# A change to a kernel

A Trainium2 kernel in raw Bass. Each change is traced through the code before it is run; then its result is given, and at the end why.

## The inputs

From the reference program:

~~~python
kernel_name = 'mk_flamingo_gated_d1_seqx_r8_ede1b4'
~~~

The reference program's inputs, by name, type and shape:

~~~text
x: float32 [8, 256, 128]
ctx_1024: float32 [8, 256, 128]
g_xattn: float32 [1]
g_ffn: float32 [1]
L0_ffn_gate_w: float32 [16, 128]
L0_ffn_gate_b: float32 [16]
L0_ffn_We1: float32 [16, 128, 64]
L0_ffn_be1: float32 [16, 64]
L0_ffn_We2: float32 [16, 64, 128]
L0_ffn_be2: float32 [16, 128]
L0_ffn_We3: float32 [16, 128, 64]
L0_ffn_be3: float32 [16, 64]
L0_ffn_ws1: float32 [128, 128]
L0_ffn_bs1: float32 [128]
L0_ffn_ws2: float32 [128, 128]
L0_ffn_bs2: float32 [128]
L0_ffn_ws3: float32 [128, 128]
L0_ffn_bs3: float32 [128]
~~~

## The kernel

This version passes the check below. Parts that the changes do not touch are left out, as marked.

~~~python
from contextlib import ExitStack
import numpy as np
import concourse.bass as bass
from concourse import mybir
F32 = mybir.dt.float32
F32R = mybir.dt.float32r
BF16 = mybir.dt.bfloat16
ALU = mybir.AluOpType
ACT = mybir.ActivationFunctionType
AX_X = mybir.AxisListType.X
P = 128
B, SEQ, D = 8, 256, 128
TPB = SEQ // P
TILES = B * TPB
H = 16
DH = D // H
UPB = 4
HPU = H // UPB
HALVES = 2
HPH = H // HALVES
QUAD = 32
BANK = 512
UNITS = B * UPB
EPS = 1e-5
MASKED = -1e30
ROWS = 64
QK = 6 * DH
R_SLOPE = QK
R_MAX = QK + 3
K_S = QK + 3
K_ST = QK + 5
E, GROUPS, TOPK = 16, 4, 2
INTER = 64
EPC = P // INTER
RCH = E // EPC
CH = RCH + 1
KEEP_GROUPS = 2
CHOOSE_STEPS = 24
POOL_NORM = 5
WARM_UP = 20
SLOTS = 3
NB1 = 2 * CH + 1
C_ID, C_MASK, C_SLOPE, C_POS, C_E, C_LOWER = 0, P, 2 * P, 2 * P + 3 * H, 2 * P + 3 * H + TPB, 2 * P + 3 * H + TPB + E
C_END = C_LOWER + GROUPS * GROUPS
def to_bfloat16(v):
    bits = v.view(np.uint32)
    return ((bits + 0x7FFF + ((bits >> 16) & 1)) & np.uint32(0xFFFF0000)).view(np.float32)
# ... lines 48 to 53 left out
    for part in range(3):
# ... lines 55 to 66 left out
def program(nc, x, ctx_in, g_xattn, g_ffn, gate_w, gate_b, We1, be1, We2, be2, We3, be3,
            ws1, bs1, ws2, bs2, ws3, bs3, const_in, spread_in, out):
    ctx = ExitStack()
    with ctx:
        def sb(name, shape, dt=F32):
            return ctx.enter_context(nc.sbuf_tensor(name, shape, dt))
        def sem(name):
            return ctx.enter_context(nc.semaphore(name))
# ... lines 75 to 79 left out
        xs = sb("xs", [P, TILES, D])
# ... lines 81 to 84 left out
        minus_half = sb("minus_half", [P, TILES])
# ... lines 86 to 110 left out
        w13l = sb("w13l", [P, 2, CH, P], F32R)
        w2 = sb("w2", [P, CH, D])
        be2f = sb("be2f", [3 * E, D])
        be2r = sb("be2r", [3 * E, D], F32R)
        spreadf = sb("spreadf", [2 * E, RCH * P])
        spreadr = sb("spreadr", [2 * E, RCH * P], F32R)
        stats2 = sb("stats2", [P, TILES, 6])
        mv2 = sb("mv2", [P, TILES, 2])
        var2 = sb("var2", [P, TILES])
        rstd2 = sb("rstd2", [P, TILES])
        xh = sb("xh", [P, TILES, D])
        xTh = sb("xTh", [P, B * SEQ], F32R)
        xTl = sb("xTl", [P, B * SEQ], F32R)
        logT = sb("logT", [E, 2, SEQ])
# ... lines 125 to 140 left out
        def psum(name, banks=1):
            return ctx.enter_context(nc.psum_tensor(name, [P, banks, BANK], F32))
        bank_t, bank_t2, bank_s, bank_st, bank_av, bank_ot = (
            psum("bank_t"), psum("bank_t2"), psum("bank_s", 2), psum("bank_st", 2), psum("bank_av"), psum("bank_ot"))
# ... lines 145 to 170 left out
        pool_passed, dve_passed, pe_passed = sem("pool_passed"), sem("dve_passed"), sem("pe_passed")
# ... lines 172 to 179 left out
        q2_ready = sem("q2_ready")
        st_done = sem("st_done")
# ... lines 182 to 185 left out
        ot_done = sem("ot_done")
        recip_done = sem("recip_done")
        o_read = sem("o_read")
        x1_ready = sem("x1_ready")
        stat2_done, aggr2_done, var2_ready = sem("stat2_done"), sem("aggr2_done"), sem("var2_ready")
        rstd2_ready = sem("rstd2_ready")
        wt_done = sem("wt_done")
        gw_hi, gw_ready = sem("gw_hi"), sem("gw_ready")
        w_hi, w_ready = sem("w_hi"), sem("w_ready")
        be2_hi, be2_ready = sem("be2_hi"), sem("be2_ready")
        small_ready = sem("small_ready")
        xh_ready = sem("xh_ready")
        xt_done = sem("xt_done")
# ... lines 199 to 224 left out
        def wait(eng, s, value):
            if not (isinstance(value, int) and value <= 0):
                eng.wait_ge(s, value)
        def back(b, j, steps, per):
            return b + (j - steps) // per, (j - steps) % per
        def exists(b):
            return not isinstance(b, int) or 0 <= b < B
        def batches(eng, body):
            body(0)
            with eng.Fori(0, (B - 2) // 2) as pair:
                body(2 * pair + 1)
                body(2 * pair + 2)
            body(B - 1)
            body(B)
        block = ctx.enter_context(nc.Block())
        @block.sync
        def _(sp):
            sp.dma_start(xs[:, 0:TPB, :], x_v[:, 0:TPB, :]).then_inc(x0_in, 16)
            sp.dma_start(cs[:, 0:TPB, :], c_v[:, 0:TPB, :]).then_inc(c0_in, 16)
            sp.dma_start(xs[:, TPB:TILES, :], x_v[:, TPB:TILES, :]).then_inc(xr_in, 16)
# ... lines 245 to 267 left out
        def _(pool):
            g = nc.gpsimd
            def parts(b, half, src, rest, cat, places, step, built):
# ... lines 271 to 274 left out
                def at(first, stride, copies):
                    return rows[:, :, first:first + stride * (copies - 1) + 1:stride, :]
                def copy(where, value):
                    return g.tensor_scalar(at(*where), value.unsqueeze(2).to_broadcast(
                        [P, TPB * HPH, where[2], DH]), 1.0, 1.0, ALU.mult, ALU.mult)
                n = 3 * (HALVES * b + half)
                copy(high, v).then_inc(step, 1)
                pool.wait_ge(step, n + 1)
                g.tensor_tensor(rest[:, :, :], v, rows[:, :, high[0], :], ALU.subtract).then_inc(step, 1)
                pool.wait_ge(step, n + 2).then_inc(pool_passed, 1)
                copy(middle, rest[:, :, :]).then_inc(step, 1)
                pool.wait_ge(step, n + 3)
                g.tensor_tensor(rows[:, :, low, :], rest[:, :, :], rows[:, :, middle[0], :],
                                ALU.subtract).then_inc(built, 1)
            def build_q(b, half):
                if not isinstance(b, int) or b > 0:
                    pool.wait_ge(t2_done, UPB * (b - 1) + 2 * half + 2).then_inc(pool_passed, 1)
                pool.wait_ge(qhat_ready, b + 1).then_inc(pool_passed, 1)
                parts(b, half, qhat, qrest, qcat, ((0, 1, 3), (3, 1, 2), 5), q_step, q_built)
            def build_k(b, half):
                if not isinstance(b, int) or b > 0:
                    pool.wait_ge(t_done, UPB * (b - 1) + 2 * half + 2).then_inc(pool_passed, 1)
                pool.wait_ge(kin_ready, b + 1).then_inc(pool_passed, 1)
                parts(b, half, kin, krest, kcat, ((1, 2, 3), (2, 2, 2), 0), k_step, k_built)
            def power(b):
                pool.wait_ge(var_ready, b + 1)
                wait(pool, qhat_ready, b)
                g.tensor_tensor(rstd[:, :], var8[:, :], minus_half[:, 0:TPB], ALU.pow).then_inc(rstd_ready, 1)
            pool.wait_ge(half_set, 1)
            build_k(0, 0)
            power(0)
            build_q(0, 0)
            build_k(0, 1)
            def low_weights(m):
                pool.wait_ge(w_hi, m + 1)
                g.tensor_tensor(w13l[:, m, :, :], w13[:, m, :, :], w13h[:, m, :, :].bitcast(F32),
                                ALU.subtract).then_inc(w_ready, 1)
            def low_biases():
                low = slice(2 * E, 3 * E)
                pool.wait_ge(be2_hi, 1)
                pool.wait_ge(w_ready, 2)
                g.tensor_tensor(be2r[low, :], be2f[low, :], be2r[low, :].bitcast(F32),
                                ALU.subtract).then_inc(be2_ready, 1)
                pool.wait_ge(be2_ready, 1)
            def power2(b):
                part = slice(TPB * b, TPB * (b + 1))
                pool.wait_ge(var2_ready, b + 1)
                g.tensor_tensor(rstd2[:, part], var2[:, part], minus_half[:, part], ALU.pow).then_inc(rstd2_ready, 1)
            def normalise(b):
                pool.wait_ge(rstd2_ready, b + 1)
                for t in range(TPB * b, TPB * (b + 1)):
                    last = g.tensor_scalar(xh[:, t, :], xs[:, t, :], mv2[:, t, 0:1], rstd2[:, t:t + 1],
                                           ALU.subtract, ALU.mult)
                last.then_inc(xh_ready, 1)
            def body(b):
                for j in range(UPB):
                    if isinstance(b, int) and b == B - 1:
                        if j == 1:
                            low_weights(0)
                        if j == 2:
                            low_weights(1)
                        if j == 3:
                            low_biases()
                    if j == 0 and exists(b):
                        build_q(b, 1)
                        if exists(b + 1):
                            power(b + 1)
                    if j == 1 and exists(b + 1):
                        build_k(b + 1, 0)
                    if j == 2 and exists(b + 1):
                        build_q(b + 1, 0)
                    if j == 3 and exists(b + 1):
                        build_k(b + 1, 1)
            batches(pool, body)
            for b in range(B):
                power2(b)
                if b < POOL_NORM:
                    normalise(b)
            def experts(b):
                for k in range(RCH):
                    if not exists(b):
                        continue
                    slot = k % SLOTS
                    pool.wait_ge(u_done, CH * b + k + 1)
                    pool.wait_ge(spread_out, RCH * b + k + 1)
                    wait(pool, w2_done, CH * b + k - SLOTS + 1)
                    g.tensor_tensor(hid[:, slot, :], u[:, slot, :], spreadc[:, slot, :], ALU.mult).then_inc(hid_done, 1)
            batches(pool, experts)
        @block.vector
        def _(dve):
            v = nc.vector
            v.memset(warm[:, :], 0.0).then_inc(warm_set, 1)
            v.memset(minus_half[:, :], -0.5).then_inc(half_set, 1)
            v.memset(ones[:, :], 1.0).then_inc(ones_set, 1)
            def tiles(b):
                return bass.ds(TPB * b, TPB)
            def make_kin(b):
                if isinstance(b, int) and b == 0:
                    dve.wait_ge(c0_in, 16)
                if isinstance(b, int) and b == 1:
                    dve.wait_ge(cr_in, 16)
                if not isinstance(b, int) or b > 0:
                    dve.wait_ge(k_built, HALVES * b).then_inc(dve_passed, 1)
                v.tensor_copy(kin[:, :, :, :], cs[:, tiles(b), :].rearrange(
                    "p n (f e) -> p f n e", f=HALVES)).then_inc(kin_ready, 1)
            def make_stats(b):
                if isinstance(b, int) and b == 0:
                    dve.wait_ge(x0_in, 16)
                if isinstance(b, int) and b == 1:
                    dve.wait_ge(xr_in, 16)
                for n in range(TPB):
                    last = v.bn_stats(stats[:, n, :], xs[:, bass.ds(TPB * b + n, 1), :])
                last.then_inc(stat_done, 1)
                dve.wait_ge(stat_done, b + 1).then_inc(dve_passed, 1)
                for n in range(TPB):
                    last = v.bn_aggr(mv[:, n, :], stats[:, n, :])
                last.then_inc(aggr_done, 1)
                dve.wait_ge(aggr_done, b + 1)
                wait(dve, rstd_ready, b)
                v.tensor_scalar(var8[:, :], mv[:, :, 1], EPS, float(DH), ALU.add, ALU.mult).then_inc(var_ready, 1)
            def make_qhat(b):
                dve.wait_ge(rstd_ready, b + 1)
                wait(dve, q_built, HALVES * b)
                for n in range(TPB):
                    last = v.tensor_scalar(qhat[:, :, n, :], xs[:, bass.ds(TPB * b + n, 1), :].rearrange(
                        "p n (f e) -> p (n f) e", f=HALVES), mv[:, n, 0:1], rstd[:, n:n + 1], ALU.subtract, ALU.mult)
                last.then_inc(qhat_ready, 1)
            def make_v(b, half):
                if not isinstance(b, int) or b > 0:
                    dve.wait_ge(av_done, UPB * (b - 1) + 2 * half + 2).then_inc(dve_passed, 1)
                src = cs[:, tiles(b), :].rearrange("p n (f h d) -> p n f h d", f=HALVES, d=DH)
                v.tensor_copy(vcat[:, half, :, :, 0:DH], src[:, :, half, :, :]).then_inc(v_ready, 1)
            def second_q(b, j):
                n = UPB * b + j
                dve.wait_ge(t2_done, n + 1)
                wait(dve, st_done, 2 * n - 2)
                v.tensor_copy(q2T[:, j % 2, :, :], ps_t2).then_inc(q2_ready, 1)
            def maximum(b, j, a):
                dve.wait_ge(s_done, 2 * (UPB * b + j) + a + 1)
                v.tensor_reduce(negmax[:, j % 2, 0, 2 * a:2 * a + 2], bank_s[:, :, 0:P], AX_X, ALU.max, negate=True)
                v.tensor_reduce(negmax[:, j % 2, 1, 2 * a:2 * a + 2], bank_s[:, :, P:3 * P], AX_X, ALU.max,
                                negate=True).then_inc(max_done, 1)
            def shift_rows(j):
                half, first = j // 2, (j % 2) * HPU
                return [qcat[:, half, :, first:first + HPU, R_MAX + part] for part in range(2)]
            def stats_2(b):
                dve.wait_ge(x1_ready, UPB * (b + 1))
                for t in range(TPB * b, TPB * (b + 1)):
                    last = v.bn_stats(stats2[:, t, :], xs[:, t, :])
                last.then_inc(stat2_done, 1)
                dve.wait_ge(stat2_done, b + 1)
                for t in range(TPB * b, TPB * (b + 1)):
                    last = v.bn_aggr(mv2[:, t, :], stats2[:, t, :])
                last.then_inc(aggr2_done, 1)
                dve.wait_ge(aggr2_done, b + 1)
                part = slice(TPB * b, TPB * (b + 1))
                v.tensor_scalar(var2[:, part], mv2[:, part, 1], EPS, None, ALU.add).then_inc(var2_ready, 1)
            def normalise(b):
                dve.wait_ge(rstd2_ready, b + 1)
                dve.wait_ge(xh_ready, POOL_NORM)
                for t in range(TPB * b, TPB * (b + 1)):
                    last = v.tensor_scalar(xh[:, t, :], xs[:, t, :], mv2[:, t, 0:1], rstd2[:, t:t + 1],
                                           ALU.subtract, ALU.mult)
                last.then_inc(xh_ready, 1)
            def low(b):
                dve.wait_ge(xth_ready, b + 1)
                at = slice(SEQ * b, SEQ * (b + 1))
                v.tensor_tensor(xTl[:, at], ps_xt[b % 2], xTh[:, at].bitcast(F32), ALU.subtract).then_inc(xtl_ready, 1)
            shifted, e_val, p_val, biased = (wide[:, n, :, :] for n in range(4))
            shift, total, inv = (one[:, n, :] for n in range(3))
            def softmax_start(part, first, last):
                n, m = slice(TPB * first, TPB * last), TPB * (last - first)
                dve.wait_ge(logit_done, last)
                v.tensor_reduce(shift[:, n], ps_logit[:, n, :], AX_X, ALU.max, negate=True).then_inc(soft_step, 1)
                dve.wait_ge(soft_step, 4 * part + 1)
                v.tensor_tensor(shifted[:, n, :], ps_logit[:, n, :], shift[:, n].unsqueeze(2).to_broadcast([P, m, E]),
                                ALU.add).then_inc(logit_ready, 1)
            def softmax_end(part, first, last):
                n, m = slice(TPB * first, TPB * last), TPB * (last - first)
                dve.wait_ge(e_ready, part + 1)
                v.tensor_reduce(total[:, n], e_val[:, n, :], AX_X, ALU.add).then_inc(soft_step, 1)
                dve.wait_ge(soft_step, 4 * part + 2)
                v.reciprocal(inv[:, n], total[:, n]).then_inc(soft_step, 1)
                dve.wait_ge(soft_step, 4 * part + 3)
                v.tensor_tensor(p_val[:, n, :], e_val[:, n, :], inv[:, n].unsqueeze(2).to_broadcast([P, m, E]),
                                ALU.mult).then_inc(soft_step, 1)
                dve.wait_ge(soft_step, 4 * part + 4)
                v.tensor_tensor(biased[:, n, :], p_val[:, n, :], gateb[:, :].unsqueeze(1).to_broadcast([P, m, E]),
                                ALU.add).then_inc(soft_done, 1)
            limited, top, numbered, hot1, hot2, weight = (choice[:, n, :, :] for n in range(6))
            per_e, per_g = [P, TPB, E], [P, TPB, GROUPS, GROUPS]
# ... lines 466 to 468 left out
            def over_e(value):
                return value.unsqueeze(2).to_broadcast(per_e)
            def choose(b, part):
                past = CHOOSE_STEPS * b
                quads = biased[:, tiles(b), :].rearrange("p n (g c) -> p (n g) c", c=E // GROUPS)
# ... lines 474 to 530 left out
                if part == 6:
                    dve.wait_ge(choose_step, past + 20)
                    v.tensor_tensor(hot2, over_e(first_of[:, :]), descending, ALU.is_equal).then_inc(choose_step, 1)
                    dve.wait_ge(choose_step, past + 21)
                    v.tensor_tensor(top, hot1, hot2, ALU.add).then_inc(choose_step, 1)
                    dve.wait_ge(choose_step, past + 22)
                    v.tensor_tensor(weight, top, p_val[:, tiles(b), :], ALU.mult).then_inc(choose_step, 1)
                if part == 7:
                    dve.wait_ge(choose_step, past + 23)
# ... lines 540 to 543 left out
                    v.tensor_tensor(ccat[:, :, 1, :], weight, ccat[:, :, 0, :].bitcast(F32),
                                    ALU.subtract).then_inc(cc_ready, 1)
            def body(b):
                for j in range(UPB):
# ... lines 548 to 565 left out
                    if exists(b):
                        dve.wait_ge(chi_done, UPB * b + j + 1)
                        v.tensor_tensor(row_lo, negmax[:, j % 2, :, :], row_hi, ALU.subtract).then_inc(c_ready, 1)
                    if exists(ob):
                        dve.wait_ge(recip_done, on + 1)
                        v.tensor_tensor(onorm[:, :, :].rearrange("p n (h d) -> p n h d", d=DH), o[:, :, :, 0:DH],
                                        rsum[:, :, :].unsqueeze(3).to_broadcast([P, TPB, HPU, DH]),
                                        ALU.mult).then_inc(o_read, 1)
                    if j == 0 and exists(b + 1):
                        make_stats(b + 1)
# ... lines 576 to 578 left out
                        make_v(b, j - 2)
                    if exists(ob):
                        dve.wait_ge(o_read, on + 1)
                        columns = slice(oj * HPU * DH, (oj + 1) * HPU * DH)
                        v.scalar_tensor_tensor(xs[:, tiles(ob), columns], onorm[:, :, :], tg[:, 0:1],
                                               xs[:, tiles(ob), columns], ALU.mult, ALU.add).then_inc(x1_ready, 1)
                    if isinstance(b, int) and b == B - 1:
                        if j == 0:
                            stats_2(0)
                        stats_2(j + 1)
                    if isinstance(b, int) and b == B:
                        if j == 0:
                            dve.wait_ge(gw_hi, 1)
                            v.tensor_tensor(gwT[:, 1, :], ps_w[:, 0:E], gwT[:, 0, :].bitcast(F32),
                                            ALU.subtract).then_inc(gw_ready, 1)
                            low(0)
                            stats_2(5)
                        if j == 1:
                            low(1)
                            stats_2(6)
                            low(2)
                            normalise(5)
                        if j == 2:
                            softmax_start(0, 0, 1)
                            low(3)
                            softmax_end(0, 0, 1)
                            normalise(6)
                            dve.wait_ge(soft_done, 1)
                            choose(0, 0)
                            low(4)
                            choose(0, 1)
                        if j == 3:
                            stats_2(7)
                            choose(0, 2)
                            low(5)
                            normalise(7)
                            choose(0, 3)
                            low(6)
                            low(7)
            make_stats(0)
            make_kin(0)
            qrows = qcat[:, :, :, :, :].rearrange("p f n h r -> p (f n h) r")
            krows = kcat[:, :, :, :, :].rearrange("p f n h r -> p (f n h) r")
            v.memset(qrows[:, :, R_MAX:ROWS], 0.0)
            v.memset(krows[:, :, R_MAX:K_ST], 1.0)
# ... lines 624 to 636 left out
            make_qhat(0)
            v.memset(vcat[:, :, :, :, :], 0.0).then_inc(values_clear, 1)
            dve.wait_ge(values_clear, 1)
            v.memset(vcat[:, :, :, :, DH].rearrange("p f n h -> p (f n) h"), 1.0)
            dve.wait_ge(tg_ready, 1)
            batches(dve, body)
            choose(0, 4)
            softmax_start(1, 1, B)
            choose(0, 5)
            choose(0, 6)
            choose(0, 7)
            softmax_end(1, 1, B)
            dve.wait_ge(soft_done, 2)
            dve.wait_ge(small_ready, 1)
            def experts(b):
                for k in range(CH):
                    pb = b - 1
                    if k == 4 and exists(pb):
                        dve.wait_ge(yt_done, pb + 1)
                        v.scalar_tensor_tensor(outb[:, :, :], ps_yt.rearrange("p (n d) -> p n d", n=TPB), tg[:, 1:2],
                                               xs[:, tiles(pb), :], ALU.mult, ALU.add).then_inc(out_ready, 1)
                    if not exists(b):
                        continue
                    if k == RCH and exists(pb):
                        dve.wait_ge(out_sent, 16 * (pb + 1))
                    c = CH * b + k
                    dve.wait_ge(silu_done, c + 1)
                    ub, uk = back(b, k, SLOTS, CH)
                    wait(dve, hid_done, RCH * ub + min(uk + 1, RCH))
                    target = u
                    if k == RCH:
                        target = hid
                        wait(dve, w2_done, c - SLOTS + 1)
                    v.scalar_tensor_tensor(target[:, k % SLOTS, :], ps_h[k % SLOTS][:, SEQ:2 * SEQ],
                                           bcol[:, CH + k:CH + k + 1], s1[:, k % SLOTS, :],
                                           ALU.add, ALU.mult).then_inc(u_done, 1)
                    if exists(b + 1) and k < RCH:
                        choose(b + 1, k)
            batches(dve, experts)
        @block.scalar
        def _(act):
# ... lines 678 to 685 left out
            def operands(b, j):
                n = UPB * b + j
                act.wait_ge(t_done, n + 1)
                wait(act, st_done, 2 * (n - UPB) + 2)
                s.copy(qkT[:, j, :, :], ps_t).then_inc(qk_ready, 1)
            def exponent(b, j, a):
                n = UPB * b + j
                act.wait_ge(st_done, 2 * n + a + 1)
                wait(act, av_done, n - 1)
                s.activation(prob[:, j % 2, 2 * a:2 * a + 2, :], bank_st[:, :, 0:3 * P], ACT.Exp).then_inc(exp_done, 1)
            def outputs(b, j):
                n = UPB * b + j
                act.wait_ge(av_done, n + 1)
                wait(act, ot_done, n - 1)
                s.copy(avT[:, j % 2, :], bank_av[:, 0, 0:SEQ]).then_inc(av_out, 1)
            def high(b):
                act.wait_ge(xt_done, b + 1)
                s.copy(xTh[:, SEQ * b:SEQ * (b + 1)], ps_xt[b % 2]).then_inc(xth_ready, 1)
            def log_out(b):
                act.wait_ge(logT_done, b + 1)
                wait(act, logit_done, b - 1)
                s.copy(logT[:, b % 2, :], ps_logT).then_inc(logT_out, 1)
            def softmax_exp(part, first, last):
                act.wait_ge(logit_ready, part + 1)
                n = slice(TPB * first, TPB * last)
                s.activation(wide[:, 1, n, :], wide[:, 0, n, :], ACT.Exp).then_inc(e_ready, 1)
            operands(0, 0)
            def body(b):
                for j in range(UPB):
                    nb, nj = back(b, j, -1, UPB)
                    eb, ej = back(b, j, 2, UPB)
                    ab, aj = back(b, j, 3, UPB)
                    if exists(eb):
                        exponent(eb, ej, 0)
                    if exists(b) and exists(nb):
                        operands(nb, nj)
                    if exists(eb):
                        exponent(eb, ej, 1)
                    if exists(ab):
                        outputs(ab, aj)
                    if isinstance(b, int) and b == B - 1:
                        if j == 0:
                            act.wait_ge(w13_in, 16 * 4)
                            s.copy(w13h[:, 0, :, :], w13[:, 0, :, :]).then_inc(w_hi, 1)
                        if j == 1:
                            s.copy(w13h[:, 1, :, :], w13[:, 1, :, :]).then_inc(w_hi, 1)
                        if j == 2:
                            act.wait_ge(small_in, 16 * 10)
                            s.copy(be2r[:, :], be2f[:, :]).then_inc(be2_hi, 1)
                            s.copy(spreadr[:, :], spreadf[:, :]).then_inc(small_ready, 1)
                    if isinstance(b, int) and b == B:
                        if j == 0:
                            act.wait_ge(wt_done, 1)
                            s.copy(bcol[:, :], ps_w[:, E:E + NB1])
                            s.copy(gwT[:, 0, :], ps_w[:, 0:E]).then_inc(gw_hi, 1)
                            high(0)
                        if j == 1:
                            high(1)
                            log_out(0)
                            high(2)
                            log_out(1)
                        if j == 2:
                            high(3)
                            softmax_exp(0, 0, 1)
                            log_out(2)
                            high(4)
                            log_out(3)
                        if j == 3:
                            high(5)
                            log_out(4)
                            high(6)
                            log_out(5)
            batches(act, body)
            high(B - 1)
            log_out(B - 2)
            log_out(B - 1)
            softmax_exp(1, 1, B)
            def weights_out(b):
                act.wait_ge(ct_done, b + 1)
                s.copy(cT[:, bass.ds(SEQ * b, SEQ)], ps_ct).then_inc(ct_ready, 1)
            weights_out(0)
            def experts(b):
                for k in range(CH):
                    c, slot = CH * b + k, k % SLOTS
                    if exists(b):
                        act.wait_ge(h_done, c + 1)
                        wait(act, u_done, c - SLOTS + 1)
                        s.activation(s1[:, slot, :], ps_h[slot][:, 0:SEQ], ACT.Silu,
                                     bias=bcol[:, k:k + 1]).then_inc(silu_done, 1)
                    if k == 1 and exists(b - 1):
                        act.wait_ge(w2_done, CH * b)
                        s.activation(yT[:, :], ps_y, ACT.Identity, bias=bcol[:, 2 * CH:NB1]).then_inc(y_out, 1)
                    if not exists(b):
                        continue
                    if k < RCH:
                        cb, ck = back(b, k, SLOTS, CH)
                        act.wait_ge(c_done, RCH * b + k + 1)
                        wait(act, hid_done, RCH * cb + min(ck + 1, RCH))
                        s.copy(spreadc[:, slot, :], ps_c[slot][:, 0:SEQ]).then_inc(spread_out, 1)
                    elif exists(b + 1):
                        weights_out(b + 1)
            batches(act, experts)
        @block.tensor
        def _(pe):
# ... lines 790 to 792 left out
            def transposed(b, j):
                n, half, first = UPB * b + j, j // 2, (j % 2) * HPU
                pe.wait_ge(q_built, HALVES * b + half + 1)
                pe.wait_ge(k_built, HALVES * b + half + 1)
                wait(pe, qk_ready, n)
                for a in range(2):
                    for which, cat in enumerate((qcat, kcat)):
                        for t in range(TPB):
                            at = (which * TPB + t) * P
                            last = transpose(ps_t[:, a, at:at + P], cat[:, half, t, first + 2 * a:first + 2 * a + 2, :]
                                             .rearrange("p h r -> p (h r)"), identb[:, :])
                last.then_inc(t_done, 1)
            def scores(b, j, a):
                n = UPB * b + j
                pe.wait_ge(qk_ready, n + 1)
                wait(pe, max_done, 2 * n + a)
                for p in range(2):
                    rows = slice(p * ROWS, p * ROWS + K_S)
                    q, k = qkT[rows, j, a, 0:SEQ], qkT[rows, j, a, SEQ:2 * SEQ]
                    diagonal = bank_s[:, p, 0:3 * P].rearrange("p (x n) -> p x n", n=P)[:, 0:3:2, :]
                    mm(diagonal, identb[:, :], mask, start=True, stop=False, skip_group_check=True)
                    mm(bank_s[:, p, 0:P], q[:, 0:P], k[:, 0:P], start=False, stop=True, skip_group_check=True)
                    last = mm(bank_s[:, p, P:3 * P], q[:, P:SEQ], k, start=False, stop=True, skip_group_check=True)
                last.then_inc(s_done, 1)
            def second(b, j):
                n, half, first = UPB * b + j, j // 2, (j % 2) * HPU
                pe.wait_ge(c_ready, n + 1)
                wait(pe, q2_ready, n)
                for a in range(2):
                    for t in range(TPB):
                        last = transpose(ps_t2[:, a, t * P:(t + 1) * P], qcat[:, half, t, first + 2 * a:first + 2 * a + 2, :]
                                         .rearrange("p h r -> p (h r)"), identb[:, :])
                last.then_inc(t2_done, 1)
            def scores_t(b, j, a):
                n = UPB * b + j
                pe.wait_ge(q2_ready, n + 1)
                wait(pe, exp_done, 2 * n + a)
                for p in range(2):
# ... lines 831 to 852 left out
            def outputs(b, j):
                n = UPB * b + j
                pe.wait_ge(av_out, n + 1)
                wait(pe, o_read, n)
                for t in range(TPB):
                    last = transpose(bank_ot[:, 0, t * P:(t + 1) * P], avT[:, j % 2, t * P:(t + 1) * P], ident)
                last.then_inc(ot_done, 1)
            def small_transposes():
                pe.wait_ge(small_in, 16 * 10)
                pe.wait_ge(max_done, 2 * UNITS)
                transpose(ps_w[:, 0:E], gwr[:, :], ident[0:E, 0:E])
                transpose(ps_w[:, E:E + NB1], brow[:, :], ident[0:NB1, 0:NB1]).then_inc(wt_done, 1)
            def tokens_t(b):
                pe.wait_ge(xh_ready, b + 1)
                wait(pe, xtl_ready, b - 1)
                for n in range(TPB):
                    last = transpose(ps_xt[b % 2][:, n * P:(n + 1) * P], xh[:, TPB * b + n, :], ident)
                last.then_inc(xt_done, 1)
            def logits(b):
                pe.wait_ge(gw_ready, 1)
                pe.wait_ge(xtl_ready, b + 1)
                wait(pe, logT_out, b)
                at = slice(SEQ * b, SEQ * (b + 1))
                mm(ps_logT, gwT[:, 0, :], xTh[:, at], start=True, stop=False)
                mm(ps_logT, gwT[:, 1, :], xTh[:, at], start=False, stop=False)
                mm(ps_logT, gwT[:, 0, :], xTl[:, at], start=False, stop=True).then_inc(logT_done, 1)
            def by_token(b):
                pe.wait_ge(logT_out, b + 1)
                if b == 1:
                    pe.wait_ge(logit_ready, 1)
                for n in range(TPB):
                    last = transpose(ps_logit[:, TPB * b + n, :], logT[:, b % 2, n * P:(n + 1) * P], ident[0:E, 0:E])
                last.then_inc(logit_done, 1)
            def keep_warm(products):
                for _ in range(products):
                    mm(bank_av[:, 0, :], warm[:, 0:P], warm[:, :], start=True, stop=True)
# ... lines 889 to 896 left out
            def body(b):
                for j in range(UPB):
                    nb, nj = back(b, j, -1, UPB)
                    pb, pj = back(b, j, 1, UPB)
                    ab, aj = back(b, j, 3, UPB)
                    ob, oj = back(b, j, 4, UPB)
                    eb, ej = back(b, j, 2, UPB)
                    if exists(b):
                        scores(b, j, 0)
                    if exists(pb):
                        second(pb, pj)
                    if exists(eb):
                        scores_t(eb, ej, 0)
                    if exists(b) and exists(nb):
                        transposed(nb, nj)
                    if isinstance(b, int) and b == 0 and j < 3:
                        keep_warm(3)
                    if exists(ob):
                        if isinstance(ob, int) and ob == 0:
                            pe.wait_ge(tg_ready, 1)
                        outputs(ob, oj)
                    if exists(b):
                        scores(b, j, 1)
                    if isinstance(b, int) and b == 0 and j < 2:
                        keep_warm(5)
                    if exists(eb):
                        scores_t(eb, ej, 1)
                    if exists(ab):
                        values(ab, aj)
                    if isinstance(b, int) and b == B:
                        if j == 0:
                            small_transposes()
                            tokens_t(0)
                        if j == 1:
                            tokens_t(1)
                            logits(0)
                            tokens_t(2)
                            logits(1)
                            by_token(0)
                        if j == 2:
                            tokens_t(3)
                            logits(2)
                            by_token(1)
                            tokens_t(4)
                            logits(3)
                            by_token(2)
                        if j == 3:
                            tokens_t(5)
                            logits(4)
                            by_token(3)
                            keep_warm(3)
                            tokens_t(6)
                            logits(5)
                            by_token(4)
            batches(pe, body)
            keep_warm(3)
            tokens_t(B - 1)
            logits(B - 2)
            by_token(B - 3)
            keep_warm(2)
            logits(B - 1)
            by_token(B - 2)
            keep_warm(2)
            by_token(B - 1)
            pe.wait_ge(w_ready, 2)
            pe.wait_ge(be2_ready, 1)
            pe.wait_ge(small_ready, 1)
            pe.wait_ge(w2_in, 16 * 2)
            def weights_t(b):
                pe.wait_ge(cc_ready, b + 1).then_inc(pe_passed, 1)
                for n in range(TPB):
                    last = transpose(ps_ct[:, n * P:(n + 1) * P], ccat[:, n, :, :].rearrange("p c e -> p (c e)").bitcast(F32), ident)
                last.then_inc(ct_done, 1)
# ... lines 970 to 988 left out
            def down(b, k):
                if k == 0:
                    wait(pe, y_out, b)
                if k < RCH:
                    pe.wait_ge(hid_done, RCH * b + k + 1)
                else:
                    pe.wait_ge(u_done, CH * b + k + 1)
                last = mm(ps_y, w2[:, k, :], hid[:, k % SLOTS, :], start=k == 0, stop=k == RCH, skip_group_check=True)
                if k == 0:
                    last = mm(ps_y, be2r[:, :], cT[:, bass.ds(SEQ * b, SEQ)], start=False, stop=False,
                              skip_group_check=True)
                last.then_inc(w2_done, 1)
            def experts(b):
                for k in range(CH):
                    if exists(b):
                        hidden(b, k)
                    db, dk = back(b, k, 2, CH)
                    if k == 3 and exists(b - 1):
                        pe.wait_ge(y_out, b)
                        for n in range(TPB):
                            last = transpose(ps_yt[:, n * P:(n + 1) * P], yT[:, n * P:(n + 1) * P], ident)
                        last.then_inc(yt_done, 1)
                    if exists(db):
                        down(db, dk)
                    if k == CH - 1 and exists(b) and exists(b + 1):
                        weights_t(b + 1)
            batches(pe, experts)
def kernel(**inputs):
# ... lines 1017 to 1029 left out
    ins = [nc.dram_tensor(name + "_in", a.shape, mybir.dt.float32, kind="ExternalInput").ap()
           for name, a in arrays.items()]
    out = nc.dram_tensor("y_out", (B * SEQ, D), mybir.dt.float32, kind="ExternalOutput").ap()
# ... lines 1033 to 1036 left out
~~~

## The check

Each version is built for the chip and then run in the instruction-level simulator with its race detector on. The run must end, and the outputs must be finite and agree with the reference within bounds. A version can fail by a data race, a semaphore race, a deadlock, NaN or inf, wrong values, a read of memory that it has not written, or a refusal by the build. The simulator fills memory that was never written with NaN and refuses most reads of bytes that still belong to an earlier tile.

## Change 1, to the kernel above

~~~diff
--- before.py
+++ after.py
@@ -36,7 +36,7 @@
 CH = RCH + 1
 KEEP_GROUPS = 2
 CHOOSE_STEPS = 24
-POOL_NORM = 5
+POOL_NORM = B - 1
 WARM_UP = 20
 SLOTS = 3
 NB1 = 2 * CH + 1
@@ -114,8 +114,10 @@
         be2r = sb("be2r", [3 * E, D], F32R)
         spreadf = sb("spreadf", [2 * E, RCH * P])
         spreadr = sb("spreadr", [2 * E, RCH * P], F32R)
-        stats2 = sb("stats2", [P, TILES, 6])
-        mv2 = sb("mv2", [P, TILES, 2])
+        stats2 = sb("stats2", [P, TPB, 6])
+        mv2 = sb("mv2", [P, TPB, 2])
+        mean2 = sb("mean2", [P, TILES])
+        centred = sb("centred", [P, TPB, D])
         var2 = sb("var2", [P, TILES])
         rstd2 = sb("rstd2", [P, TILES])
         xh = sb("xh", [P, TILES, D])
@@ -189,6 +191,7 @@
         x1_ready = sem("x1_ready")
         stat2_done, aggr2_done, var2_ready = sem("stat2_done"), sem("aggr2_done"), sem("var2_ready")
         rstd2_ready = sem("rstd2_ready")
+        centred_done = sem("centred_done")
         wt_done = sem("wt_done")
         gw_hi, gw_ready = sem("gw_hi"), sem("gw_ready")
         w_hi, w_ready = sem("w_hi"), sem("w_ready")
@@ -317,15 +320,18 @@
                                 ALU.subtract).then_inc(be2_ready, 1)
                 pool.wait_ge(be2_ready, 1)
             def power2(b):
-                part = slice(TPB * b, TPB * (b + 1))
-                pool.wait_ge(var2_ready, b + 1)
-                g.tensor_tensor(rstd2[:, part], var2[:, part], minus_half[:, part], ALU.pow).then_inc(rstd2_ready, 1)
+                part = bass.ds(TPB * b, TPB)
+                pool.wait_ge(var2_ready, b + 1).then_inc(pool_passed, 1)
+                g.tensor_tensor(rstd2[:, part], var2[:, part], minus_half[:, 0:TPB], ALU.pow).then_inc(rstd2_ready, 1)
             def normalise(b):
-                pool.wait_ge(rstd2_ready, b + 1)
-                for t in range(TPB * b, TPB * (b + 1)):
-                    last = g.tensor_scalar(xh[:, t, :], xs[:, t, :], mv2[:, t, 0:1], rstd2[:, t:t + 1],
-                                           ALU.subtract, ALU.mult)
-                last.then_inc(xh_ready, 1)
+                part = bass.ds(TPB * b, TPB)
+                shape = [P, TPB, D]
+                pool.wait_ge(rstd2_ready, b + 1).then_inc(pool_passed, 1)
+                g.tensor_tensor(centred[:, :, :], xs[:, part, :], mean2[:, part].unsqueeze(2).to_broadcast(shape),
+                                ALU.subtract).then_inc(centred_done, 1)
+                pool.wait_ge(centred_done, b + 1).then_inc(pool_passed, 1)
+                g.tensor_tensor(xh[:, part, :], centred[:, :, :], rstd2[:, part].unsqueeze(2).to_broadcast(shape),
+                                ALU.mult).then_inc(xh_ready, 1)
             def body(b):
                 for j in range(UPB):
                     if isinstance(b, int) and b == B - 1:
@@ -345,11 +351,11 @@
                         build_q(b + 1, 0)
                     if j == 3 and exists(b + 1):
                         build_k(b + 1, 1)
+                    if j == 3 and exists(b - 1):
+                        power2(b - 1)
+                        if not isinstance(b, int) or b <= POOL_NORM:
+                            normalise(b - 1)
             batches(pool, body)
-            for b in range(B):
-                power2(b)
-                if b < POOL_NORM:
-                    normalise(b)
             def experts(b):
                 for k in range(RCH):
                     if not exists(b):
@@ -418,22 +424,22 @@
                 half, first = j // 2, (j % 2) * HPU
                 return [qcat[:, half, :, first:first + HPU, R_MAX + part] for part in range(2)]
             def stats_2(b):
-                dve.wait_ge(x1_ready, UPB * (b + 1))
-                for t in range(TPB * b, TPB * (b + 1)):
-                    last = v.bn_stats(stats2[:, t, :], xs[:, t, :])
+                dve.wait_ge(x1_ready, UPB * (b + 1)).then_inc(dve_passed, 1)
+                for n in range(TPB):
+                    last = v.bn_stats(stats2[:, n, :], xs[:, bass.ds(TPB * b + n, 1), :])
                 last.then_inc(stat2_done, 1)
-                dve.wait_ge(stat2_done, b + 1)
-                for t in range(TPB * b, TPB * (b + 1)):
-                    last = v.bn_aggr(mv2[:, t, :], stats2[:, t, :])
+                dve.wait_ge(stat2_done, b + 1).then_inc(dve_passed, 1)
+                for n in range(TPB):
+                    last = v.bn_aggr(mv2[:, n, :], stats2[:, n, :])
                 last.then_inc(aggr2_done, 1)
-                dve.wait_ge(aggr2_done, b + 1)
-                part = slice(TPB * b, TPB * (b + 1))
-                v.tensor_scalar(var2[:, part], mv2[:, part, 1], EPS, None, ALU.add).then_inc(var2_ready, 1)
+                dve.wait_ge(aggr2_done, b + 1).then_inc(dve_passed, 1)
+                v.tensor_copy(mean2[:, tiles(b)], mv2[:, :, 0])
+                v.tensor_scalar(var2[:, tiles(b)], mv2[:, :, 1], EPS, None, ALU.add).then_inc(var2_ready, 1)
             def normalise(b):
                 dve.wait_ge(rstd2_ready, b + 1)
                 dve.wait_ge(xh_ready, POOL_NORM)
                 for t in range(TPB * b, TPB * (b + 1)):
-                    last = v.tensor_scalar(xh[:, t, :], xs[:, t, :], mv2[:, t, 0:1], rstd2[:, t:t + 1],
+                    last = v.tensor_scalar(xh[:, t, :], xs[:, t, :], mean2[:, t:t + 1], rstd2[:, t:t + 1],
                                            ALU.subtract, ALU.mult)
                 last.then_inc(xh_ready, 1)
             def low(b):
@@ -582,38 +588,32 @@
                         columns = slice(oj * HPU * DH, (oj + 1) * HPU * DH)
                         v.scalar_tensor_tensor(xs[:, tiles(ob), columns], onorm[:, :, :], tg[:, 0:1],
                                                xs[:, tiles(ob), columns], ALU.mult, ALU.add).then_inc(x1_ready, 1)
-                    if isinstance(b, int) and b == B - 1:
-                        if j == 0:
-                            stats_2(0)
-                        stats_2(j + 1)
+                    if j == 3 and exists(b - 1):
+                        stats_2(b - 1)
                     if isinstance(b, int) and b == B:
                         if j == 0:
                             dve.wait_ge(gw_hi, 1)
                             v.tensor_tensor(gwT[:, 1, :], ps_w[:, 0:E], gwT[:, 0, :].bitcast(F32),
                                             ALU.subtract).then_inc(gw_ready, 1)
                             low(0)
-                            stats_2(5)
+                            low(1)
                         if j == 1:
-                            low(1)
-                            stats_2(6)
+                            softmax_start(0, 0, 1)
                             low(2)
-                            normalise(5)
-                        if j == 2:
-                            softmax_start(0, 0, 1)
-                            low(3)
                             softmax_end(0, 0, 1)
-                            normalise(6)
                             dve.wait_ge(soft_done, 1)
                             choose(0, 0)
+                        if j == 2:
+                            low(3)
+                            choose(0, 1)
                             low(4)
-                            choose(0, 1)
+                            choose(0, 2)
                         if j == 3:
-                            stats_2(7)
-                            choose(0, 2)
                             low(5)
+                            choose(0, 3)
                             normalise(7)
-                            choose(0, 3)
                             low(6)
+                            choose(0, 4)
                             low(7)
             make_stats(0)
             make_kin(0)
@@ -640,7 +640,6 @@
             v.memset(vcat[:, :, :, :, DH].rearrange("p f n h -> p (f n) h"), 1.0)
             dve.wait_ge(tg_ready, 1)
             batches(dve, body)
-            choose(0, 4)
             softmax_start(1, 1, B)
             choose(0, 5)
             choose(0, 6)
@@ -739,25 +738,25 @@
                             s.copy(bcol[:, :], ps_w[:, E:E + NB1])
                             s.copy(gwT[:, 0, :], ps_w[:, 0:E]).then_inc(gw_hi, 1)
                             high(0)
-                        if j == 1:
                             high(1)
                             log_out(0)
+                        if j == 1:
+                            log_out(1)
                             high(2)
-                            log_out(1)
+                            softmax_exp(0, 0, 1)
+                            log_out(2)
                         if j == 2:
                             high(3)
-                            softmax_exp(0, 0, 1)
-                            log_out(2)
+                            log_out(3)
                             high(4)
-                            log_out(3)
+                            log_out(4)
                         if j == 3:
                             high(5)
-                            log_out(4)
+                            log_out(5)
                             high(6)
-                            log_out(5)
+                            log_out(6)
             batches(act, body)
             high(B - 1)
-            log_out(B - 2)
             log_out(B - 1)
             softmax_exp(1, 1, B)
             def weights_out(b):
@@ -865,6 +864,8 @@
             def tokens_t(b):
                 pe.wait_ge(xh_ready, b + 1)
                 wait(pe, xtl_ready, b - 1)
+                if b == 1:
+                    pe.wait_ge(q2_ready, UNITS)
                 for n in range(TPB):
                     last = transpose(ps_xt[b % 2][:, n * P:(n + 1) * P], xh[:, TPB * b + n, :], ident)
                 last.then_inc(xt_done, 1)
@@ -927,35 +928,35 @@
                         if j == 0:
                             small_transposes()
                             tokens_t(0)
-                        if j == 1:
                             tokens_t(1)
                             logits(0)
-                            tokens_t(2)
+                        if j == 1:
                             logits(1)
                             by_token(0)
+                            tokens_t(2)
+                            logits(2)
+                            by_token(1)
                         if j == 2:
                             tokens_t(3)
-                            logits(2)
-                            by_token(1)
-                            tokens_t(4)
                             logits(3)
                             by_token(2)
-                        if j == 3:
-                            tokens_t(5)
+                            tokens_t(4)
                             logits(4)
                             by_token(3)
+                        if j == 3:
                             keep_warm(3)
-                            tokens_t(6)
+                            tokens_t(5)
                             logits(5)
                             by_token(4)
+                            keep_warm(2)
+                            tokens_t(6)
+                            logits(6)
+                            by_token(5)
             batches(pe, body)
-            keep_warm(3)
+            by_token(B - 2)
             tokens_t(B - 1)
-            logits(B - 2)
-            by_token(B - 3)
             keep_warm(2)
             logits(B - 1)
-            by_token(B - 2)
             keep_warm(2)
             by_token(B - 1)
             pe.wait_ge(w_ready, 2)
~~~

### Trace

1. The hunks, in order.
   - `POOL_NORM` goes from 5 to `B - 1` = 7.
   - `stats2` and `mv2` shrink to TPB = 2 tiles; `mean2` [P,16] and `centred` [P,2,128] are new. Semaphore `centred_done` is new.
   - Pool `power2` and `normalise` take `bass.ds` slices; `normalise` becomes two `tensor_tensor`. Both move from after `batches` into `body` at j == 3 for batch b-1.
   - DVE `stats_2` uses the small buffers, copies `mean2`, and moves to j == 3 of every body with b-1. DVE `normalise` reads `mean2`.
   - The b == B schedules of DVE, ACT and PE are reordered; `choose(0, 4)` moves into the body; `tokens_t(1)` gains a wait on `q2_ready` 32.

2. Space: `centred` adds 1024 bytes per partition and `mean2` 64; `stats2` gives back 14·24 = 336 and `mv2` 14·8 = 112. Growth is 640 bytes, and the full total cannot be formed from the printed lines.

3. Which batches run? `batches` calls body(0), 1..6 in the Fori, then 7 and 8. At 0, `exists(-1)` is false. Symbolic b gives batches 0..5, body(7) gives 6, body(8) gives 7. So `stats_2` and `power2` run 8 times. Pool `normalise` runs for symbolic b and for 7 (7 <= 7), not for 8: batches 0..6, so `xh_ready` reaches 7. DVE `normalise(7)` waits for 7 and makes 8. `xh_ready` has two incrementers, ordered by that wait.

4. Is `xs` final when `stats_2(b-1)` reads it? At (b, 3), `ob, oj` = (b-1, 3), and its `x1_ready` increment comes just above, bringing the count to 4(b-1)+4 = 4b. The wait is `UPB * ((b-1) + 1)` = 4b. For b = 1: 4; for b = 8: 32. It matches on every trip.

5. Reuse of `stats2` and `mv2`. `bn_stats` of the next batch overwrites what `bn_aggr` read; the `aggr2_done` wait has already confirmed that read. `mv2` is read by the `mean2` copy and the `var2` op before the next `bn_aggr` overwrites it. For a middle trip, `var2_ready` feeds Pool `power2`, and Pool's later `q_built` and `k_built` feed DVE waits such as those in `make_kin` and `make_qhat` before the next `stats_2`. For 6 then 7, `normalise(6)` raises `xh_ready` to 7 and body(8) has no Pool build. There, a whole body of DVE ops and the `stat2_done` wait stand between the old reader and the new writer, and that count is raised by a `bn_stats` issued after the old reader. The `stat2_done` increment is on a `bn_stats` issued after both reads, so with it waited the write cannot overtake them there.

6. Does `var2_ready` also cover `mean2`, whose copy carries no increment? The copy is issued just before the incrementing op on the same FIFO engine. The Trainium skill's VectorE page warns that the per-op drain is no visibility fence for a following read, but here the reader is on Pool and waits for the later op's completion, after the copy's own. DVE `normalise(7)` reads `mean2` after `rstd2_ready` 8, which passes through Pool.

7. Pool's `centred`: the subtract raises `centred_done`, waited at b+1 before the multiply: 1 for batch 0, 7 for batch 6. The next subtract overwrites it one body later, after Pool waits on `step` for its own intervening ops. For b = 7, `build_q(7, 1)` supplies those. Each core handles the same 16 partitions in both instructions, so the skill's warning about different Q7 cores does not bite. All operands are SBUF, which GPSIMD may access. `minus_half[:, 0:TPB]` was set before `half_set`.

8. Can the Pool wait at (b, 3) close a cycle in the loop? It needs DVE through (b, 3). DVE and PE in body b need Pool's `power(b+1)` at j 0, `build_k(b+1, 0)` at j 1, `build_q(b+1, 0)` at j 2: `transposed(b+1, 0)` at j 3 needs just the first halves. `build_k(b+1, 1)` is issued before `power2(b-1)`. Nothing printed in body b needs Pool's body b+1. At b = 7, `low_biases` needs only ACT's j 2 copies.

9. Final body, j 0. PE: `tokens_t(0)` (`xh_ready` 1), `tokens_t(1)` (`q2_ready` 32), `logits(0)`. ACT: `gw_hi`, `high(0)`, `high(1)`, `log_out(0)`. DVE: `gw_ready`, `low(0)`, `low(1)`. `low(1)` needs `tokens_t(1)`, hence `second_q(7, 3)`. Its call site is left out; PE issues `second(7, 3)` at this j 0, so a call in the same DVE step, ahead of the tail, satisfies 32. A call one step later would deadlock, but no printed line shows that.

10. Is moving `tokens_t(1)` and `logits(0)` from j 1 to j 0 safe in PSUM? The lines that place `ps_logT`, `ps_xt` and `ps_w` in banks are left out. Before the move, `logits(0)` had no wait for `exp_done` 64, though `exponent(7, 3)` could still be reading `bank_st`, and `bank_av` and `bank_ot` were in use until j 2 and j 3. So `ps_logT` lies in the score or transpose banks, and `small_transposes` waits `max_done` 64. The second transpose bank formerly was freed through `scores_t(7, 3)`'s `q2_ready` 32 at j 1; the new explicit wait restores exactly that. `ps_w` readers end before `gw_ready`.

11. j 1 and j 2. PE `logits(1)` needs `xtl_ready` 2 and `logT_out` 1, both from j 0. `by_token(0)` gives `logit_done` 1, DVE `softmax_start` gives `logit_ready`; `tokens_t(2)` needs `xtl_ready` 1. ACT: `log_out(1)`, `high(2)`, exponent, `log_out(2)`; DVE `low(2)` then `softmax_end`. `logits(2)` needs `xtl_ready` 3 and `logT_out` 2; `by_token(1)` needs `logT_out` 3 and `logit_ready` 1. At j 2, `logits(3)` needs 4 and 3, `logits(4)` needs 5 and 4; ACT's `log_out(3)` and `log_out(4)` need `logit_done` 2 and 3, already issued. No cycle.

12. j 3 and the tail. `outputs(7, 3)` waits `av_out` 32, which frees `bank_av` for `keep_warm`. DVE does `stats_2(7)`, then `low(5)`, which needs ACT `high(5)` and `tokens_t(5)` (`xh_ready` 6). `normalise(7)` needs Pool's `power2(7)`, which needs only `var2_ready` 8. `low(6)` precedes `logits(6)` (`xtl_ready` 7, `logT_out` 6). `by_token(6)` needs `log_out(6)`, whose `logit_done` 5 comes from `by_token(4)`. `tokens_t(7)` needs `xh_ready` 8; `low(7)` needs `high(7)`. `log_out(7)` needs `logit_done` 6, then `by_token(7)`. Each index 0..7 occurs once per function.

13. `choose(0, 0..7)` keeps its order, with part 4 now in the last body's j 3; its body is partly left out, and it works on batch 0, whose softmax ended at j 1.

14. Weighing: values are the same subtract and multiply, and every traced count matches. The riskiest new access is `tokens_t(1)` writing its bank a step earlier, closed by `pe.wait_ge(q2_ready, UNITS)`. The residual doubt is the unseen place of `second_q` and register-held slices on Pool. The forecast is a pass.

Verdict before the run: it passes the check (chance of passing: 82 in 100).

### Result

The version passed the check.

## Why change 1 passed

A near version failed with a data race:

~~~text
PsumBankConflict: PSUM bank conflict (core 0): PE WRITE(bank_t2) and the earlier DVE READ(bank_t2) both use PSUM bank 1, partitions 0-31, and nothing orders them: the earlier instruction is DVE instruction #446 and engine PE is only synchronized with DVE instructions through #437.
Prior Instruction I-1242 : DVE TensorCopy wait:S[st_done]>=60 out=[dt.bfloat16@q2T_set+512:[[1024, 128], [1, 512]]] in=[dt.bfloat16@bank_t2_set:[[1024, 128], [1, 512]]]  update:S[q2_ready]++1
[cut]
~~~

From that version to this one:

~~~diff
--- before.py
+++ after.py
@@ -865,4 +865,6 @@
                 pe.wait_ge(xh_ready, b + 1)
                 wait(pe, xtl_ready, b - 1)
+                if b == 1:
+                    pe.wait_ge(q2_ready, UNITS)
                 for n in range(TPB):
                     last = transpose(ps_xt[b % 2][:, n * P:(n + 1) * P], xh[:, TPB * b + n, :], ident)
~~~

The place most likely to break is `tokens_t(1)`. The change issues it at j 0 of the last body, where it writes `ps_xt[1]`. The near version's message puts that write in `bank_t2`, PSUM bank 1. It also names the earlier access: DVE instruction #446, I-1242, the copy into `q2T` that waits for `st_done` 60. Since `second_q` waits for `2 * n - 2`, n is 31, so this is unit (7, 3), whose `q2_ready` increment is the 32nd.

At j 0 PE has just issued `second(7, 3)` into that bank. In `tokens_t(1)`, `xh_ready` 2 concerns other data and `wait(pe, xtl_ready, b - 1)` is a wait for 0, so it is not issued. The near version therefore knew DVE only through #437.

In the kernel before the change, `tokens_t(1)` stood at j 1, after `scores_t(7, 3, 0)`, whose `pe.wait_ge(q2_ready, n + 1)` is 32. Moving the call forward dropped that order. `if b == 1: pe.wait_ge(q2_ready, UNITS)` restores it, since `UNITS` is 32; the near version differs only by these two lines.

The deciding rule is in the message and agrees with the Trainium skill's PSUM page: two engines on one bank and quadrant need an order between them. The near version on a chip was not run.

The trace in hindsight. The forecast was right. Step 10 decided it: the new wait replaces the `q2_ready` 32 that `scores_t(7, 3)` used to supply, and the near version's message confirms the bank and the unit.

Step 11 is false in "`by_token(1)` needs `logT_out` 3": `b + 1` is 2. Step 8 is false in "`low_biases` needs only ACT's j 2 copies": it also waits for `w_ready` 2, which rests on `w_hi` 1 and 2 from ACT's j 0 and j 1 copies. Step 5 is false in naming `k_built` and `make_kin`: `make_kin(b + 2)` waits for `k_built` 2(b + 2), which `build_k(b + 1, 1)` supplies before Pool issues `power2(b - 1)`. The `q_built` wait in `make_qhat(b + 2)` does order the reuse for b up to 5, where that call exists, since it needs `build_q(b + 1, 1)` from Pool's next body.

Step 9 left open where `second_q(7, 3)` is called, a left-out line; the pass shows that the wait for 32 is met. Step 10 inferred the place of `ps_logT` without its lines; the pass shows no conflict there in the simulator.

To carry over. When a call that writes a reused PSUM bank moves earlier on its engine, list the waits of the calls it now precedes, find which one ordered it behind the bank's last reader, and check that the moved call, or a wait still ahead of it on its engine, gives that order.
